# A change to a kernel

A Trainium2 kernel in Tile. Each change is traced through the code before it is run; then its result is given, and at the end why.

## The inputs

From the reference program:

~~~python
kernel_name = 'mk_conv_preact_d2_conv_nhwc32_825e79'
~~~

The reference program's inputs, by name, type and shape:

~~~text
x: float32 [16, 256, 32, 32]
L0_conv_pos_embedding: float32 [1, 1024, 256]
L0_conv_w_qkv: float32 [256, 384]
L0_conv_w_out: float32 [128, 256]
L0_conv_b_out: float32 [256]
L0_conv_w_ff1: float32 [256, 128]
L0_conv_b_ff1: float32 [128]
L0_conv_w_ff2: float32 [128, 256]
L0_conv_b_ff2: float32 [256]
L0_conv_g1: float32 [256]
L0_conv_beta1: float32 [256]
L0_conv_g2: float32 [256]
L0_conv_beta2: float32 [256]
L1_conv_rel_h: float32 [1, 256, 1, 32]
L1_conv_rel_w: float32 [1, 256, 32, 1]
L1_conv_gate_w: float32 [256, 256, 3]
L1_conv_gate_b: float32 [256]
L1_conv_in_proj_w: float32 [1024, 256]
L1_conv_conv_w: float32 [512, 1, 4]
L1_conv_conv_b: float32 [512]
L1_conv_x_proj_w: float32 [144, 512]
L1_conv_dt_proj_w: float32 [512, 16]
L1_conv_dt_proj_b: float32 [512]
L1_conv_A_log: float32 [512, 64]
L1_conv_D: float32 [512]
L1_conv_out_proj_w: float32 [256, 512]
~~~

## The kernel

This version passes the check below.

~~~python
from contextlib import ExitStack
from functools import partial
from itertools import chain, cycle
import concourse.bass as bass
import concourse.tile as tile
from concourse import mybir
from concourse._compat import with_exitstack
from concourse.bass import ds, ts
from concourse.masks import make_identity
F32 = mybir.dt.float32
BF16 = mybir.dt.bfloat16
AF = mybir.ActivationFunctionType
ALU = mybir.AluOpType
AX = mybir.AxisListType
PSUM = bass.MemoryType.PSUM
DRAM = bass.MemoryType.DRAM
P = 128
C = 256
KC = C // P
L = 1024
HL = 512
NG = 16
HEADS, DH = 4, 32
INNER = HEADS * DH
NJ = L // P
DI = 512
ND = DI // P
NS = 64
RANK = 16
CONV = 4
TB = 512
NT = L // TB
SLOTS = 16
UNITS = ND * NT * 4 * 8
_COLS = {}
_n = 0
for _name, _w in (
    ("b_out", KC), ("b_ff2", KC), ("g1", KC), ("beta1", KC), ("g2", KC), ("beta2", KC),
    ("b_ff1", 1), ("conv_b", ND), ("dt_b", ND), ("D", ND),
    ("conv_w", ND * CONV), ("rel_h", KC * 32), ("rel_w", KC * 32), ("A_log", ND * NS),
):
    _COLS[_name] = (_n, _w)
    _n += _w
NV = _n
@with_exitstack
def attention_then_scan_kernel(
    ctx: ExitStack,
    tc: tile.TileContext,
    x: bass.AP,
    pos: bass.AP,
    w_qk: bass.AP,
    w_v: bass.AP,
    w_out: bass.AP,
    w_ff1: bass.AP,
    w_ff2: bass.AP,
    w_gate: bass.AP,
    w_in: bass.AP,
    w_x: bass.AP,
    w_dt: bass.AP,
    w_o: bass.AP,
    gate_bias: bass.AP,
    vecs: bass.AP,
    out: bass.AP,
):
    nc = tc.nc
    B = x.shape[0]
    def pool(name, bufs, **kw):
        return ctx.enter_context(tc.tile_pool(name=name, bufs=bufs, **kw))
    const = pool("const", 1)
    wts = pool("wts", 1)
    wide = pool("wide", 10)
    half = pool("half", 4)
    ptp = pool("ptp", 4)
    small = pool("small", 2)
    dutp = pool("dutp", 7)
    blk = pool("blk", 2)
    hst = pool("hst", 1)
    dram = pool("dram", 2, space=DRAM)
    dram1 = pool("dram1", 1, space=DRAM)
    aps = pool("aps", 4, space=PSUM)
    yps = pool("yps", 1, space=PSUM)
    accp = pool("accp", 1, space=PSUM)
    mm = pool("mm", 2, space=PSUM)
    alone = cycle((mm, aps, aps))
    beside = {"scan": False}
    def psum(name, dims=P):
        src = mm if beside["scan"] else next(alone)
        return src.tile([P, HL], F32, name=name, tag="mm" if src is mm else "a")[:dims]
    def work(name, n=L):
        return wide.tile([P, L + 2 + CONV], F32, name=name, tag="wide")[:, :n]
    def hwork(name):
        return half.tile([P, HL], F32, name=name, tag="half")
    def hs(h):
        return ts(h, HL)
    vec = const.tile([P, NV], F32, name="vec")
    nc.sync.dma_start(vec, vecs)
    def col(name, i=0, n=1):
        o, w = _COLS[name]
        assert i + n <= w
        return vec[:, o + i : o + i + n]
    gate_b = const.tile([1, C], F32, name="gate_b")
    nc.sync.dma_start(gate_b, gate_bias)
    one_row = const.tile([1, P], F32, name="one_row")
    nc.vector.memset(one_row, 1.0)
    ident = const.tile([P, P], F32, name="ident")
    make_identity(nc, ident)
    avg = const.tile([P, P], F32, name="avg")
    nc.vector.memset(avg, 1.0 / C)
    eps = const.tile([P, 1], F32, name="eps")
    nc.vector.memset(eps, 1e-5)
    cwh = const.tile([P, ND * CONV], F32, name="cwh")
    nc.vector.tensor_scalar(cwh, col("conv_w", 0, ND * CONV), 0.5, None, ALU.mult)
    cbh = const.tile([P, ND], F32, name="cbh")
    nc.vector.tensor_scalar(cbh, col("conv_b", 0, ND), 0.5, None, ALU.mult)
    a_neg = work("a_neg", ND * NS)
    nc.scalar.activation(a_neg, col("A_log", 0, ND * NS), AF.Exp)
    nc.vector.tensor_scalar(a_neg, a_neg, -1.0, None, ALU.mult)
    acol = const.tile([P, DI // 2], F32, name="acol")
    a2 = work("a2", 2 * P).rearrange("p (j n i) -> p j n i", j=2, i=2)
    for k in range(ND):
        ps = psum("acol_ps")[:, :64].rearrange("p (q s) -> p q s", q=4)
        nc.vector.memset(a2, 0.0)
        for j in range(2):
            nc.vector.tensor_copy(a2[:, j, :, j], a_neg[:, ts(k, NS)])
        for j in range(2):
            nc.tensor.matmul(
                ps, a2[:, j].rearrange("p n i -> p (n i)"),
                ident.rearrange("p (q j s) -> p q j s", q=4, j=2)[:, :, j],
                start=(j == 0), stop=(j == 1),
            )
        nc.scalar.copy(acol[:, ts(k, 64)].rearrange("p (q s) -> p q s", q=4), ps)
    pick = const.tile([P, 8, NS, 2], BF16, name="pick")
    for e in range(2):
        some = ident[ds(64 * e, 48), ds(64 * e, 48)].rearrange("p (r j i) -> p r i j", r=3, j=2)
        one = work("one", 16).rearrange("p (i j) -> p i j", j=2)[ds(64 * e, 48)]
        nc.vector.tensor_tensor(one, some[:, 0], some[:, 1], ALU.add)
        nc.vector.tensor_tensor(one, one, some[:, 2], ALU.add)
        nc.vector.tensor_copy(
            pick[ds(64 * e, 48)], one.unsqueeze(2).to_broadcast([48, 8, NS, 2])
        )
    par = const.tile([P, 2], F32, name="par")
    for j in range(2):
        nc.vector.tensor_reduce(par[:, j : j + 1], ident[:, j:P:2], AX.X, ALU.add)
    turn = const.tile([P, 4, 2, 16], F32, name="turn")
    grid = ident.rearrange("p (m e j) -> p e j m", e=4, j=2)
    for e in range(4):
        nc.vector.tensor_copy(turn[:, e], grid[:, e])
    ones = dram1.tile([1, L], F32, name="ones", tag="ones")
    t = work("ones_s")[:1]
    nc.vector.memset(t, 1.0)
    nc.sync.dma_start(ones, t)
    rel = dram1.tile([C, L], F32, name="rel", tag="rel")
    for k in range(KC):
        t = work("rel_s").rearrange("p (i j) -> p i j", j=32)
        rh = col("rel_h", 32 * k, 32).unsqueeze(1).to_broadcast([P, 32, 32])
        rw = col("rel_w", 32 * k, 32).unsqueeze(2).to_broadcast([P, 32, 32])
        nc.vector.tensor_copy(t, rh)
        nc.vector.tensor_tensor(t, t, rw, ALU.add)
        nc.sync.dma_start(rel[ts(k, P), :], t)
    def weights(*specs):
        w = wts.tile([P, 4672], F32, name="w", tag="w")
        at, views, fetches = 0, [], []
        for src, k in specs:
            n = src.shape[-1]
            if k == 0:
                v = w[: src.shape[0], at : at + n]
                at += n
            else:
                v = w[:, at : at + k * n].rearrange("p (k e) -> p k e", k=k)
                src = src.rearrange("(k p) e -> p k e", p=P)
                at += k * n
            views.append(v)
            fetches.append(partial(nc.sync.dma_start, v, src))
        return views, fetches
    def along(steps, fetches):
        for share in steps:
            if fetches:
                fetches.pop(0)()
            yield share
        assert not fetches
    def grouped(ap):
        return ap.rearrange("p (h g t) -> p h g t", g=NG, t=2)
    def over_group(s):
        return s.unsqueeze(1).unsqueeze(3).to_broadcast([P, L // (2 * NG), NG, 2])
    def group_norm(src, dst):
        def sum_of(part, s, k):
            view = part.rearrange("p (h g t) -> p g h t", g=NG, t=2)
            nc.vector.tensor_reduce(s[:, k, :], view, AX.XY, ALU.add)
        def mean_of(s, name):
            m = psum(f"{name}_ps")[:, :NG]
            for k in range(KC):
                nc.tensor.matmul(m, avg, s[:, k, :], start=(k == 0), stop=(k == KC - 1))
            return m
        per = C / (C * L / NG)
        s = small.tile([P, KC, NG], F32, name="gn_s", tag="gn_s")
        sum_of(src[0], s, 0)
        yield 1.2
        sum_of(src[1], s, 1)
        m = mean_of(s, "gn_m")
        yield 1.2
        s = small.tile([P, KC, NG], F32, name="gn_q", tag="gn_s")
        qs = []
        nc.vector.tensor_scalar(m, m, per, None, ALU.mult)
        for k in range(KC):
            nc.vector.tensor_tensor(grouped(dst[k]), grouped(src[k]), over_group(m), ALU.subtract)
            q = work("gn_sq")
            nc.scalar.activation(q, dst[k], AF.Square)
            qs.append(q)
            yield 1.2
        sum_of(qs[0], s, 0)
        yield 1.2
        sum_of(qs[1], s, 1)
        del qs, q
        v = mean_of(s, "gn_v")
        yield 1.2
        nc.scalar.activation(v, v, AF.Ln, bias=eps, scale=per)
        nc.scalar.activation(v, v, AF.Exp, scale=-0.5)
        yield 1.5
        for k in range(KC):
            nc.vector.tensor_tensor(grouped(dst[k]), grouped(dst[k]), over_group(v), ALU.mult)
            yield 1.2
    def layer_norm(src, dst, g, b):
        def mean_of(parts, name):
            m = psum(name)
            for k in range(KC):
                nc.tensor.matmul(m, avg, parts[k], start=(k == 0), stop=(k == KC - 1))
            return m
        def centre(h, m):
            qs = []
            for k in range(KC):
                d = dst[k][:, hs(h)]
                nc.vector.tensor_tensor(d, src[k][:, hs(h)], m, ALU.subtract)
                q = hwork("ln_sq")
                nc.scalar.activation(q, d, AF.Square)
                qs.append(q)
            return qs
        m = mean_of([t[:, hs(0)] for t in src], "ln_m")
        yield 1
        q0 = centre(0, m)
        m = mean_of([t[:, hs(1)] for t in src], "ln_m")
        yield 1.2
        q1 = centre(1, m)
        vs = [mean_of(q0, "ln_v")]
        yield 1.2
        vs.append(mean_of(q1, "ln_v"))
        yield 1
        for v in vs:
            nc.scalar.activation(v, v, AF.Ln, bias=eps)
        for v in vs:
            nc.scalar.activation(v, v, AF.Exp, scale=-0.5)
        yield 2
        for h in range(2):
            for k in range(KC):
                d = dst[k][:, hs(h)]
                nc.vector.tensor_tensor(d, d, vs[h], ALU.mult)
                nc.scalar.activation(d, d, AF.Identity, bias=col(b, k), scale=col(g, k))
            yield 1.2
    state = [dict() for _ in range(B)]
    def fetch(to, src, k):
        t = work("xs")
        nc.sync.dma_start(t, src[ts(k, P), :])
        to.append(t)
    def fetches(to, src, n=KC):
        return [partial(fetch, to, src, k) for k in range(n)]
    def first_norm(b):
        xs, tok = [], []
        kept = state[b]["kept"] = dram.tile([C, L], F32, name="kept", tag="kept")
        if "x" in state[b]:
            xs = state[b].pop("x")
        else:
            for go in fetches(xs, x[b]):
                go()
            yield 0.7
        gn = [work("gn") for _ in range(KC)]
        yield from along(group_norm(xs, gn), fetches(tok, pos))
        for k in range(KC):
            nc.vector.tensor_tensor(tok[k], tok[k], gn[k], ALU.add)
            nc.sync.dma_start(kept[ts(k, P), :], tok[k])
            yield 1.4
    def attention_layer(b):
        (wqk_s, wv_s, wout_s, wff1_s, wff2_s), bring = weights(
            (w_qk, KC), (w_v, KC), (w_out, 1), (w_ff1, KC), (w_ff2, 1)
        )
        kept = state[b]["kept"]
        if "tok" not in state[b]:
            for go in fetches(state[b].setdefault("tok", []), kept):
                go()
            yield 1
        tok = state[b].pop("tok")
        xn = [work("xn") for _ in range(KC)]
        yield from along(layer_norm(tok, xn, "g1", "beta1"), bring)
        vv = []
        for g in range(2):
            t = work("vv").rearrange("p (j h e) -> p j h e", j=NJ // 2, h=HEADS)
            nc.vector.memset(t[:, :, :, DH:], 1.0)
            ps = psum("v_ps").rearrange("p (j e) -> p j e", j=NJ // 2)
            for j in range(NJ // 2):
                for k in range(KC):
                    nc.tensor.matmul(
                        ps[:, j, :], xn[k][:, ts(g * (NJ // 2) + j, P)], wv_s[:, k, :],
                        start=(k == 0), stop=(k == KC - 1),
                    )
            nc.scalar.copy(t[:, :, :, :DH], ps.rearrange("p j (h d) -> p j h d", h=HEADS))
            vv.append(t)
            yield 1
        def query_key(pair):
            qa, ka = work("qa"), work("ka")
            for e in range(2):
                nc.sync.dma_start(ka[2 * DH * e + DH : 2 * DH * e + DH + 1], ones)
            for hf in range(2):
                ps = psum("qk_ps")
                for k in range(KC):
                    nc.tensor.matmul(
                        ps, wqk_s[:, k, ts(pair, P)], xn[k][:, hs(hf)],
                        start=(k == 0), stop=(k == KC - 1),
                    )
                for e in range(2):
                    o = 2 * DH * e
                    nc.scalar.activation(
                        qa[o : o + DH, hs(hf)], ps[o : o + DH], AF.Copy, scale=DH**-0.5
                    )
                    nc.scalar.copy(ka[o : o + DH, hs(hf)], ps[o + DH : o + 2 * DH])
                    yield 1
            return qa, ka
        ao = sums = None
        av = None
        def evacuate(pair, hf, e):
            h, o = 2 * pair + e, 2 * DH * e
            nc.scalar.copy(ao[ts(h, DH), hs(hf)], av[o : o + DH])
            nc.scalar.copy(sums[ts(h, DH), hs(hf)], av[o + DH : o + 2 * DH])
        for pair in range(HEADS // 2):
            qa, ka = yield from query_key(pair)
            mx = small.tile([P, 2, NJ, 2], F32, name="mx", tag="mx")
            waiting = []
            def maxima():
                for s, e, c, hf in waiting:
                    nc.vector.tensor_reduce(mx[:, e, c, hf : hf + 1], s, AX.X, ALU.max)
                waiting.clear()
            for c in range(NJ):
                for hf in range(2):
                    maxima()
                    for e in range(2):
                        r = ds(2 * DH * e, DH)
                        s = psum("s_ps")
                        nc.tensor.matmul(s, qa[r, ts(c, P)], ka[r, hs(hf)], start=True, stop=True)
                        waiting.append((s, e, c, hf))
                    yield 1.1
            maxima()
            neg = small.tile([P, 2, NJ], F32, name="neg", tag="neg")
            nc.vector.tensor_reduce(neg, mx, AX.X, ALU.max, negate=True)
            for e in range(2):
                o = 2 * DH * e + DH
                for hf in range(2):
                    row = psum("row_ps", 1)
                    for c in range(NJ // 2):
                        i = hf * (NJ // 2) + c
                        nc.tensor.matmul(
                            row[:, ts(c, P)], neg[:, e, i : i + 1], ident, start=True, stop=True
                        )
                    nc.scalar.copy(qa[o : o + 1, hs(hf)], row)
                yield 1.2
            if pair == 0:
                ao, sums = work("ao"), work("sums")
            for hf in range(2):
                pts = []
                def values(j):
                    for e in range(2):
                        nc.tensor.matmul(
                            av[ts(e, 2 * DH)],
                            vv[j // (NJ // 2)][:, j % (NJ // 2), 2 * pair + e, :], pts[e],
                            start=(j == 0), stop=(j == NJ - 1),
                        )
                    pts.clear()
                for j in range(NJ):
                    scores = []
                    for e in range(2):
                        r = ds(2 * DH * e, DH + 1)
                        s = psum("st_ps")
                        nc.tensor.matmul(s, ka[r, ts(j, P)], qa[r, hs(hf)], start=True, stop=True)
                        scores.append(s)
                    if j == 1:
                        av = accp.tile([P, HL], F32, name="av", tag="av")
                    if pts:
                        values(j - 1)
                    for s in scores:
                        pt = ptp.tile([P, HL], F32, name="pt", tag="pt")
                        nc.scalar.activation(pt, s, AF.Exp)
                        pts.append(pt)
                    if j == 0 and hf == 1:
                        evacuate(pair, 0, 1)
                    yield 1.5
                values(NJ - 1)
                evacuate(pair, hf, 0)
                yield 1
            evacuate(pair, 1, 1)
            yield 1
        den = dram.tile([2, HEADS, L], F32, name="den", tag="den")
        nc.sync.dma_start(den[0], sums[::DH, :])
        few = small.tile([P, HEADS * L // P], F32, name="few", tag="few")
        rows = [den[i].rearrange("h (p c) -> (h p) c", c=HEADS * L // P) for i in range(2)]
        yield 0.6
        nc.sync.dma_start(few, rows[0])
        yield 0.6
        tok = []
        for go in fetches(tok, kept):
            go()
            yield 0.8
        yield 0.8
        nc.vector.reciprocal(few, few)
        yield 0.6
        nc.sync.dma_start(rows[1], few)
        yield 0.6
        for h in range(HEADS):
            nc.sync.dma_start(sums[ts(h, DH)], den[1, h : h + 1].partition_broadcast(DH))
            if h % 2 == 1:
                yield 0.8
        yield 0.8
        yield 0.8
        outs = []
        for hf in range(2):
            nc.vector.tensor_tensor(ao[:, hs(hf)], ao[:, hs(hf)], sums[:, hs(hf)], ALU.mult)
            for k in range(KC):
                for i, ps in outs:
                    if i == k:
                        t = tok[k][:, hs(0)]
                        nc.vector.scalar_tensor_tensor(t, ps, col("b_out", k), t, ALU.add, ALU.add)
            outs.clear()
            for k in range(KC):
                ps = psum("o_ps")
                nc.tensor.matmul(ps, wout_s[:, 0, ts(k, P)], ao[:, hs(hf)], start=True, stop=True)
                outs.append((k, ps))
            yield 1.5
        for k, ps in outs:
            t = tok[k][:, hs(1)]
            nc.vector.scalar_tensor_tensor(t, ps, col("b_out", k), t, ALU.add, ALU.add)
        del outs, ps
        yield 1.2
        xs = []
        xn = [work("xn2") for _ in range(KC)]
        yield from along(layer_norm(tok, xn, "g2", "beta2"), fetches(xs, x[b]))
        hdn = work("hdn")
        f1 = []
        for hf in range(2):
            nc.vector.tensor_tensor(xs[hf], xs[hf], tok[hf], ALU.add)
            ps = psum("f1_ps")
            for k in range(KC):
                nc.tensor.matmul(
                    ps, wff1_s[:, k, :], xn[k][:, hs(hf)], start=(k == 0), stop=(k == KC - 1)
                )
            f1.append(ps)
            yield 1.5
        for hf in range(2):
            nc.scalar.activation(hdn[:, hs(hf)], f1[hf], AF.Gelu, bias=col("b_ff1"))
        yield 2
        outs = []
        for hf in range(3):
            for k, ps in enumerate(outs):
                t = xs[k][:, hs(hf - 1)]
                nc.vector.scalar_tensor_tensor(t, ps, col("b_ff2", k), t, ALU.add, ALU.add)
            outs = []
            for k in range(KC if hf < 2 else 0):
                ps = psum("f2_ps")
                nc.tensor.matmul(ps, wff2_s[:, 0, ts(k, P)], hdn[:, hs(hf)], start=True, stop=True)
                outs.append(ps)
            yield 1.2
        state[b]["xs"] = xs
        state[b]["xr"] = dram.tile([C, L], F32, name="xr", tag="xr")
    def scan_inputs(b):
        st = state[b]
        (win_s, wg_s, wx_s, wdt_s), bring = weights(
            (w_in, KC), (w_gate.rearrange("c t o -> c (t o)"), KC), (w_x, ND), (w_dt, 0)
        )
        wg_s = wg_s.rearrange("p k (t o) -> p k t o", t=3)
        xs = st.pop("xs")
        xp = [work("xp", L + 2) for _ in range(KC)]
        body = [t[:, 1 : L + 1] for t in xp]
        for t in xp:
            nc.vector.memset(t[:, 0:1], 0.0)
            nc.vector.memset(t[:, L + 1 : L + 2], 0.0)
        rels = []
        yield from along(
            group_norm(xs, body),
            [partial(nc.sync.dma_start, st["xr"][ts(k, P), :], xs[k]) for k in range(KC)]
            + fetches(rels, rel) + bring,
        )
        del xs
        for k in range(KC):
            nc.vector.tensor_tensor(body[k], body[k], rels[k], ALU.add)
            yield 1.4
        del rels
        zs = dram.tile([DI, L], F32, name="zs", tag="zs")
        ready = []
        def finish_z():
            for d, hf, z, t, ps in ready:
                nc.vector.scalar_tensor_tensor(z[:, hs(hf)], t, 1.0, ps, ALU.add, ALU.mult)
                if hf == 1:
                    nc.sync.dma_start(zs[ts(d, P), :], z)
            ready.clear()
        for d in range(ND):
            z = work("z")
            for hf in range(2):
                finish_z()
                ps = psum("z_ps")
                for k in range(KC):
                    nc.tensor.matmul(
                        ps, win_s[:, k, ds(DI + d * P, P)], body[k][:, hs(hf)],
                        start=(k == 0), stop=(k == KC - 1),
                    )
                t = hwork("z_t")
                nc.scalar.activation(t, ps, AF.Tanh, scale=0.5)
                ready.append((d, hf, z, t, ps))
                yield 1
        del z, t, ps
        us, ups = [], []
        ud = dram.tile([DI, L], F32, name="ud", tag="ud")
        gs = dram.tile([C, L], F32, name="gs", tag="gs")
        def project(d, hf):
            if hf == 0:
                ups.append(work("up", L + CONV - 1))
                nc.vector.memset(ups[d][:, : CONV - 1], 0.0)
                us.append(work("u"))
            ps = psum("u_ps")
            for k in range(KC):
                nc.tensor.matmul(
                    ps, win_s[:, k, ts(d, P)], body[k][:, hs(hf)],
                    start=(k == 0), stop=(k == KC - 1),
                )
            last = d * CONV + CONV - 1
            nc.scalar.copy(ups[d][:, ds(CONV - 1 + hf * HL, HL)], ps)
            nc.scalar.activation(
                us[d][:, hs(hf)], ps, AF.Identity,
                bias=cbh[:, d : d + 1], scale=cwh[:, last : last + 1],
            )
        def tap(d, t):
            i = d * CONV + t
            u = us[d]
            nc.vector.scalar_tensor_tensor(
                u, ups[d][:, t : t + L], cwh[:, i : i + 1], u, ALU.mult, ALU.add
            )
        gates = {}
        def gate(o, hf, q):
            if (hf, q) == (0, 0):
                gates["g"] = work("g")
            if q == 0:
                gates["ps"] = psum("g_ps")
            g, ps = gates["g"], gates["ps"]
            first = o * HL + hf * 2 + q
            for i in range(3 * KC):
                k, t = divmod(i, 3)
                nc.tensor.matmul(
                    ps[:, ts(q, C)], xp[k][:, ds(first + t, P, 4)], wg_s[:, k, t, :],
                    start=(i == 0), stop=False,
                )
            nc.tensor.matmul(ps[:, ts(q, C)], one_row, gate_b, start=False, stop=True)
            if q == 1:
                nc.scalar.activation(g[:, hs(hf)], ps, AF.Tanh, scale=0.5)
                if hf == 1:
                    nc.sync.dma_start(gs[ts(o, P), :], g)
        finish_z()
        project(0, 0)
        yield 1
        project(0, 1)
        yield 1
        for d in range(ND):
            for t in range(2):
                tap(d, t)
                if d + 1 < ND:
                    project(d + 1, t)
                yield 1.6
            tap(d, 2)
            nc.scalar.activation(ups[d][:, :L], us[d], AF.Tanh)
            gate(d // 2, d % 2, 0)
            yield 1.6
            nc.vector.scalar_tensor_tensor(us[d], ups[d][:, :L], 1.0, us[d], ALU.add, ALU.mult)
            ups[d] = None
            nc.sync.dma_start(ud[ts(d, P), :], us[d])
            gate(d // 2, d % 2, 1)
            yield 1.6
        gates.clear()
        del xp, body
        dt, bc = work("dt"), work("bc")
        for hf in range(2):
            for dst, lo, n in ((dt, 0, RANK), (bc, RANK, 2 * NS)):
                ps = psum("x_ps", n)
                for d in range(ND):
                    nc.tensor.matmul(
                        ps, wx_s[:, d, lo : lo + n], us[d][:, hs(hf)],
                        start=(d == 0), stop=(d == ND - 1),
                    )
                nc.scalar.copy(dst[:n, hs(hf)], ps)
                yield 1.6
        rows = dram.tile([2 * NS, L], F32, name="rows", tag="rows")
        nc.sync.dma_start(rows, bc)
        dps = dram.tile([ND * 3 * P, L], BF16, name="dps", tag="dps")
        dus = dram.tile([ND * NT * P, TB], F32, name="dus", tag="dus")
        dpv = dps.rearrange("(k q e p x) t -> k p e q x t", k=ND, q=4, e=2, p=3)
        duv = dus.rearrange("(k t d) c -> k d t c", k=ND, t=NT)
        def begin(d, hf):
            ps = psum("d_ps")
            nc.tensor.matmul(ps, wdt_s[:, ts(d, P)], dt[:RANK, hs(hf)], start=True, stop=True)
            e = hwork("sp_e")
            nc.scalar.activation(e, ps, AF.Abs, bias=col("dt_b", d))
            nc.scalar.activation(e, e, AF.Exp, scale=-1.0)
            return ps, e
        def more(d, ps, e):
            s = hwork("sp_s")
            nc.scalar.activation(s, e, AF.Copy, bias=1.0)
            nc.scalar.activation(ps, ps, AF.Relu, bias=col("dt_b", d))
            return ps, e, s
        def rest(ps, e, s):
            nc.vector.scalar_tensor_tensor(ps, s, 1.0, ps, ALU.subtract, ALU.subtract)
            nc.vector.tensor_tensor(ps, ps, e, ALU.subtract)
        items = [begin(0, 0)]
        yield 1
        for d in range(ND):
            items = [more(d, *items[0]), begin(d, 1)]
            yield 1
            items[1] = more(d, *items[1])
            rest(*items[0])
            yield 1.4
            rest(*items[1])
            for ps, e, s in items:
                nc.scalar.activation(s, s, AF.Ln)
            yield 1.7
            pc = [ptp.tile([P, L], BF16, name="pc", tag="pt") for _ in range(3)]
            for hf, (ps, e, s) in enumerate(items):
                nc.vector.tensor_tensor(ps, s, ps, ALU.subtract)
                nc.scalar.copy(pc[0][:, hs(hf)], ps)
            yield 1.4
            du = work("du")
            for hf, (ps, e, s) in enumerate(items):
                nc.vector.tensor_tensor(du[:, hs(hf)], us[d][:, hs(hf)], ps, ALU.mult)
            nc.sync.dma_start(duv[d], du.rearrange("d (t c) -> d t c", t=NT))
            yield 1.4
            for hf, (ps, e, s) in enumerate(items):
                nc.vector.tensor_tensor(ps, ps, pc[0][:, hs(hf)], ALU.subtract)
                nc.scalar.copy(pc[1][:, hs(hf)], ps)
            yield 1.4
            for hf, (ps, e, s) in enumerate(items):
                nc.vector.tensor_tensor(pc[2][:, hs(hf)], ps, pc[1][:, hs(hf)], ALU.subtract)
            items, ps, e, s = [], None, None, None
            for p in range(3):
                for e in range(2):
                    nc.sync.dma_start(dpv[d, p, e], pc[p][e:P:2])
            if d + 1 < ND:
                items = [begin(d + 1, 0)]
            yield 1.4
        st.update(zs=zs, gs=gs, ud=ud, rows=rows, dps=dps, dus=dus)
        st["ys"] = dram.tile([DI, L], F32, name="ys", tag="ys")
        yield 1
    GATE = 26.6
    def gate_and_store(b):
        st = state[b]
        (wo_s,), bring = weights((w_o, ND))
        ys, us, zs, gs, xs = [], [], [], [], []
        come = [
            partial(fetch, to, st[name], d)
            for d in range(ND) for to, name in ((ys, "ys"), (us, "ud"), (zs, "zs"))
        ]
        come.insert(1, bring[0])
        for go in come[:4]:
            go()
            yield 0.7
        come = come[4:] + [
            partial(fetch, to, st[name], k) for k in range(KC) for to, name in ((gs, "gs"), (xs, "xr"))
        ]
        for d in range(ND):
            come.pop(0)()
            nc.vector.scalar_tensor_tensor(us[d], us[d], col("D", d), ys[d], ALU.mult, ALU.add)
            ys[d] = None
            yield 1.3
            come.pop(0)()
            nc.vector.tensor_tensor(us[d], us[d], zs[d], ALU.mult)
            zs[d] = None
            yield 1.3
            if d + 1 < ND:
                come.pop(0)()
                yield 0.7
        if b + 2 < B:
            come += fetches(state[b + 2].setdefault("tok", []), state[b + 2]["kept"])
        ready = []
        def finish():
            for o, hf, ps in ready:
                nc.vector.scalar_tensor_tensor(ps, gs[o][:, hs(hf)], 1.0, ps, ALU.add, ALU.mult)
                t = xs[o][:, hs(hf)]
                nc.vector.scalar_tensor_tensor(t, ps, 0.25, t, ALU.mult, ALU.add)
                if hf == 1:
                    nc.sync.dma_start(out[b, ts(o, P), :], xs[o])
            ready.clear()
        for o in range(KC):
            for hf in range(2):
                ps = psum("m_ps")
                for q in range(2):
                    first = o * HL + hf * 2 + q
                    for d in range(ND):
                        nc.tensor.matmul(
                            ps[:, ts(q, C)], us[d][:, ds(first, P, 4)], wo_s[:, d, :],
                            start=(d == 0), stop=(d == ND - 1),
                        )
                    if q == 0:
                        finish()
                    if come:
                        come.pop(0)()
                    yield 1.1
                ready.append((o, hf, ps))
        finish()
        del ps
        yield 1
        st.clear()
    units = [
        (b, t, k, q, i)
        for b in range(B) for t in range(NT) for k in range(ND) for q in range(4) for i in range(8)
    ]
    blocks, loaded, decays = {}, {}, {}
    now = {}
    def load(n):
        b, t, k, q, i = units[n]
        st = state[b]
        if (k, q, i) == (0, 0, 0):
            bt = blk.tile([P, TB], F32, name="bt", tag="bt")
            ct = blk.tile([P, TB], F32, name="ct", tag="ct")
            for v, lo in ((bt, 0), (ct, NS)):
                src = st["rows"][lo : lo + NS, ts(t, TB)]
                nc.sync.dma_start(v, src.unsqueeze(1).to_broadcast([NS, 2, TB]))
            blocks[b, t] = {"bt": bt, "ct": ct}
        if i == 0:
            pieces = blk.tile([P, TB], BF16, name="pieces", tag="pieces")
            for e in range(2):
                src = st["dps"][ds(((k * 4 + q) * 2 + e) * 48, 48), ts(t, TB)]
                nc.sync.dma_start(pieces[ds(64 * e, 48)], src)
            blocks[b, t, k, q] = pieces
        du = dutp.tile([P, 2, TB], F32, name="dub", tag="dub")
        src = st["dus"][ts(k * NT + t, P)].rearrange(
            "(q j i e) c -> q i j (e c)", q=4, j=2, i=8
        )[q, i]
        nc.sync.dma_start(
            du.rearrange("p e c -> p (e c)"),
            src.unsqueeze(0).to_broadcast([NS, 2, 2 * TB]),
        )
        loaded[n] = du
    def inputs(n):
        b, t = units[n][:2]
        for e in range(2):
            v = loaded[n][:, e, :]
            nc.gpsimd.tensor_tensor(v, v, blocks[b, t]["bt"], ALU.mult)
    def decay(n):
        b, t, k, q, i = units[n]
        pieces = blocks[b, t, k, q]
        decays[n] = [aps.tile([P, TB], F32, name="a", tag="a") for _ in range(2)]
        for e in (1, 0):
            a, r = decays[n][e], ds(64 * e, 48)
            w = pick[r, i].rearrange("p n j -> p (n j)")
            nc.tensor.matmul(a, w, pieces[r], start=True, stop=True)
        for e, a in enumerate(decays[n]):
            at = 64 * k + 16 * q + 2 * i + e
            nc.scalar.activation(a, a, AF.Exp, scale=acol[:, at : at + 1])
    def scan(n, e):
        b, t, k, q, i = units[n]
        if (i, e) == (0, 0):
            if (t, k, q) == (0, 0, 0):
                now["last"] = blk.tile([P, DI // 2], F32, name="last", tag="last")
            now["h", q % 2] = hst.tile([P, SLOTS, TB], F32, name=f"h{q % 2}", tag=f"h{q % 2}")
        at = 64 * k + 16 * q + 2 * i + e
        first = now["last"][:, at : at + 1] if t else 0.0
        nc.vector.tensor_tensor_scan(
            now["h", q % 2][:, 2 * i + e, :], decays[n][e], loaded[n][:, e, :], first,
            ALU.mult, ALU.add,
        )
        if e == 1:
            del decays[n], loaded[n]
    def spread_c(b, t):
        if t == 0:
            now["cd"] = hst.tile([P, TB // 16, P], F32, name="cd", tag="cd")
            nc.gpsimd.memset(now["cd"], 0.0)
        ct = blocks[b, t]["ct"].rearrange("p (a c e) -> p a c e", c=4, e=4)
        for c in range(4):
            for j in range(2):
                nc.scalar.activation(
                    now["cd"][:, :, 40 * c + j : 40 * c + j + 7 : 2], ct[:, :, c],
                    AF.Identity, scale=par[:, j : j + 1],
                )
    def outputs(b, t, k, q):
        if (k, q) == (0, 0):
            now["yb"] = yps.tile([P, HL], F32, name="yb", tag="yb")
            nc.vector.memset(now["yb"][:, 256:], 0.0)
        cd, yb, hbuf = now["cd"], now["yb"], now["h", q % 2]
        out4 = yb[:, 256:].rearrange("p (j a m e) -> p a e j m", a=2, j=2, e=4)
        if t == 0:
            nc.scalar.copy(now["last"][:, ds(64 * k + 16 * q, 16)], hbuf[:, :, TB - 1])
        for half in range(2):
            for s in range(4):
                for c in range(4):
                    for g in range(4):
                        at = 128 * s + 64 * half + 16 * g + 4 * c
                        nc.tensor.matmul(
                            yb[ts(g, 32), ts(s, 64)],
                            cd[:, at // 16, ts(c, 32)], hbuf[:, :, at : at + 4],
                            start=(c == 0), stop=(c == 3),
                        )
                if s == 1:
                    yield
            y2 = blk.tile([P, 256], F32, name="y2", tag="y2")
            nc.scalar.copy(y2, yb[:, :256])
            yield
            for e in range(4):
                for s in range(4):
                    nc.tensor.matmul(
                        out4[32 * s : 32 * s + 16, half, e],
                        y2[:, 64 * s + e : 64 * s + 64 : 4], turn[:, e],
                        start=True, stop=True,
                    )
            if half == 0:
                yield
        yo = blk.tile([P, 256], F32, name="yo", tag="yo")
        nc.scalar.copy(yo, yb[:, 256:])
        yield
        to = state[b]["ys"][ds(k * P + 32 * q, 32), ts(t, TB)].rearrange(
            "(j i) (s c) -> s i j c", j=2, s=4
        )
        for s in range(4):
            nc.sync.dma_start(
                to[s], yo[32 * s : 32 * s + 16].rearrange("p (j c) -> p j c", j=2)
            )
    def prepare(b):
        return chain(first_norm(b), attention_layer(b), scan_inputs(b))
    steps = sum(prepare(0))
    AHEAD, LEAD = 6, 4
    beside["scan"] = True
    for n in range(AHEAD):
        load(n)
    for n in range(LEAD):
        inputs(n)
    for n in range(2):
        decay(n)
    running = []
    side, rate, due = iter(()), 0.0, 0.0
    for n, (b, t, k, q, i) in enumerate(units):
        at = n % UNITS
        if at == 0:
            parts = [prepare(b + 1)] if b + 1 < B else []
            total = steps * len(parts)
            if b > 0:
                parts = [first_norm(b + 1), gate_and_store(b - 1), attention_layer(b + 1), scan_inputs(b + 1)]
                if b + 1 == B:
                    parts = parts[1:2]
                total += GATE
            side = chain(*parts)
            rate, due = total / (UNITS - AHEAD - 3), 0.0
        if at == UNITS - AHEAD:
            for _ in side:
                pass
            if b + 2 < B:
                for go in fetches(state[b + 2].setdefault("x", []), x[b + 2]):
                    go()
        if n + AHEAD < len(units):
            load(n + AHEAD)
        if n + LEAD < len(units):
            inputs(n + LEAD)
        scan(n, 0)
        scan(n, 1)
        if n + 2 < len(units):
            decay(n + 2)
        if at >= (1 if b + 1 < B else 8):
            due += rate
            while due > 0.0:
                due -= next(side, 1e9)
        for g in list(running):
            if next(g, g) is g:
                running.remove(g)
        if i == 0 and n > 0:
            g = outputs(*units[n - 1][:4])
            next(g)
            running.append(g)
        if (k, q, i) == (0, 0, 6):
            spread_c(b, t)
    for g in running:
        for _ in g:
            pass
    for _ in outputs(*units[-1][:4]):
        pass
    beside["scan"] = False
    for _ in gate_and_store(B - 1):
        pass
    last = {}
    order = mybir.DependencyInfo(mybir.DependencyClass.NoSync, mybir.DependencyReason.DATA)
    queues = (
        mybir.EngineType.PE, mybir.EngineType.Activation,
        mybir.EngineType.DVE, mybir.EngineType.Pool,
    )
    for ins in list(nc.cur_bb.bb.instructions):
        if ins.engine in queues:
            if ins.engine in last:
                tc.add_manual_dep(ins, last[ins.engine], order, reason="program order")
            last[ins.engine] = ins.name
def kernel(**inputs):
    import numpy as np
    import concourse.bacc as bacc
    from concourse.bass_utils import run_bass_kernel_spmd
    a0 = {k[8:]: np.asarray(v) for k, v in inputs.items() if k.startswith("L0_conv_")}
    a1 = {k[8:]: np.asarray(v) for k, v in inputs.items() if k.startswith("L1_conv_")}
    x = np.asarray(inputs["x"])
    B = x.shape[0]
    def by_part(v, k):
        return v.reshape(k, P, -1).transpose(1, 0, 2).reshape(P, -1)
    qkv = a0["w_qkv"].reshape(C, 3, HEADS, DH)
    parts = {
        "b_out": by_part(a0["b_out"], KC), "b_ff2": by_part(a0["b_ff2"], KC),
        "g1": by_part(a0["g1"], KC), "beta1": by_part(a0["beta1"], KC),
        "g2": by_part(a0["g2"], KC), "beta2": by_part(a0["beta2"], KC),
        "b_ff1": by_part(a0["b_ff1"], 1),
        "conv_b": by_part(a1["conv_b"], ND), "dt_b": by_part(a1["dt_proj_b"], ND),
        "D": by_part(a1["D"], ND), "conv_w": by_part(a1["conv_w"], ND),
        "rel_h": by_part(a1["rel_h"], KC), "rel_w": by_part(a1["rel_w"], KC),
        "A_log": by_part(a1["A_log"], ND),
    }
    arrays = {
        "x": x.reshape(B, C, L),
        "pos": a0["pos_embedding"][0].T,
        "w_qk": qkv[:, :2].transpose(0, 2, 1, 3).reshape(C, 2 * INNER),
        "w_v": qkv[:, 2].reshape(C, INNER),
        "w_out": a0["w_out"],
        "w_ff1": a0["w_ff1"],
        "w_ff2": a0["w_ff2"],
        "w_gate": a1["gate_w"].transpose(1, 2, 0),
        "w_in": a1["in_proj_w"].T,
        "w_x": a1["x_proj_w"].T,
        "w_dt": a1["dt_proj_w"].T,
        "w_o": a1["out_proj_w"].T,
        "gate_bias": a1["gate_b"][None],
        "vecs": np.concatenate([parts[n] for n in _COLS], axis=1),
    }
    arrays = {f"in_{k}_dram": np.ascontiguousarray(v) for k, v in arrays.items()}
    nc = bacc.Bacc("TRN2", target_bir_lowering=False, num_devices=1)
    args = [
        nc.dram_tensor(k, v.shape, mybir.dt.from_np(v.dtype), kind="ExternalInput").ap()
        for k, v in arrays.items()
    ]
    args.append(nc.dram_tensor("out_0_dram", (B, C, L), F32, kind="ExternalOutput").ap())
    with tile.TileContext(nc) as tc:
        attention_then_scan_kernel(tc, *args)
    r = run_bass_kernel_spmd(nc, [arrays], core_ids=[0])
    return r.results[0]["out_0_dram"].reshape(x.shape)
~~~

## The check

Each version is built for the chip and then run in the instruction-level simulator with its race detector on. The run must end, and the outputs must be finite and agree with the reference within bounds. A version can fail by a data race, a semaphore race, a deadlock, NaN or inf, wrong values, a read of memory that it has not written, or a refusal by the build. The simulator fills memory that was never written with NaN and refuses most reads of bytes that still belong to an earlier tile. Tile gives a tile its slot at its first write; tiles of one tag take their slots in the order in which the code first writes them, while other ready work may be reordered; a deadlock over slots is found when the kernel is built. The race detector takes semaphore waits and drains, with what follows from them, as order. Queue order serves between TensorE's matmuls and transposes, except in the row-tile case below; on another engine it does not order a compute instruction's write after an earlier compute instruction's read, whatever the distance. It also counts as data races, when nothing orders them, two engines on one PSUM bank and 32-partition quadrant, reads included; two matmuls from different row tiles of one tiling mode into one bank and quadrant; and two Pool instructions in which different Q7 cores both read or both write the same 16 partitions, the cores being counted from each operand's start partition. A wait on an engine's compute instruction covers its earlier compute instructions. Most reads of SBUF or PSUM bytes last written under another tensor's name are refused, padding included.

## Change 1, to the kernel above

~~~diff
--- before.py
+++ after.py
@@ -92,8 +92,9 @@
         return half.tile([P, HL], F32, name=name, tag="half")
     def hs(h):
         return ts(h, HL)
-    vec = const.tile([P, NV], F32, name="vec")
-    nc.sync.dma_start(vec, vecs)
+    NC = NV - ND * NS
+    vec = const.tile([P, NC], F32, name="vec")
+    nc.sync.dma_start(vec, vecs[:, :NC])
     def col(name, i=0, n=1):
         o, w = _COLS[name]
         assert i + n <= w
@@ -113,7 +114,8 @@
     cbh = const.tile([P, ND], F32, name="cbh")
     nc.vector.tensor_scalar(cbh, col("conv_b", 0, ND), 0.5, None, ALU.mult)
     a_neg = work("a_neg", ND * NS)
-    nc.scalar.activation(a_neg, col("A_log", 0, ND * NS), AF.Exp)
+    nc.sync.dma_start(a_neg, vecs[:, NC:])
+    nc.scalar.activation(a_neg, a_neg, AF.Exp)
     nc.vector.tensor_scalar(a_neg, a_neg, -1.0, None, ALU.mult)
     acol = const.tile([P, DI // 2], F32, name="acol")
     a2 = work("a2", 2 * P).rearrange("p (j n i) -> p j n i", j=2, i=2)
@@ -281,6 +283,13 @@
         (wqk_s, wv_s, wout_s, wff1_s, wff2_s), bring = weights(
             (w_qk, KC), (w_v, KC), (w_out, 1), (w_ff1, KC), (w_ff2, 1)
         )
+        def bring_qk():
+            for k in range(KC):
+                src = w_qk[ts(k, P), :].rearrange("p (h s e) -> s p h e", h=HEADS, s=2)
+                for i in range(2):
+                    to = wqk_s[:, k, ts(i, P)].rearrange("p (h e) -> p h e", h=HEADS)
+                    nc.sync.dma_start(to, src[i])
+        bring[0] = bring_qk
         kept = state[b]["kept"]
         if "tok" not in state[b]:
             for go in fetches(state[b].setdefault("tok", []), kept):
@@ -289,6 +298,64 @@
         tok = state[b].pop("tok")
         xn = [work("xn") for _ in range(KC)]
         yield from along(layer_norm(tok, xn, "g1", "beta1"), bring)
+        q4, k4 = work("q4"), work("k4")
+        qas, kas = [], []
+        def spaced(to, src, pair):
+            t = work("sp")
+            for e in range(2):
+                nc.sync.dma_start(t[ds(2 * DH * e, DH)], src[ts(2 * pair + e, DH)])
+            to.append(t)
+        for i, (t, scale) in enumerate(((q4, DH**-0.5), (k4, 1.0))):
+            for hf in range(2):
+                ps = psum("qk_ps")
+                for k in range(KC):
+                    nc.tensor.matmul(
+                        ps, wqk_s[:, k, ts(i, P)], xn[k][:, hs(hf)], start=(k == 0), stop=(k == KC - 1)
+                    )
+                nc.scalar.activation(t[:, hs(hf)], ps, AF.Copy, scale=scale)
+                yield 1
+        mx = small.tile([P, 2, 2 * NJ, 2], F32, name="mx", tag="mx")
+        waiting = []
+        def maxima():
+            for s, g, c, hf in waiting:
+                nc.vector.tensor_reduce(mx[:, g, c, hf : hf + 1], s, AX.X, ALU.max)
+            waiting.clear()
+        def against(pair, e):
+            o = 2 * DH * e + DH
+            nc.sync.dma_start(kas[pair][o : o + 1], ones)
+        to_space = [
+            partial(spaced, to, src, pair)
+            for pair in range(HEADS // 2) for to, src in ((qas, q4), (kas, k4))
+        ] + [partial(against, pair, e) for pair in range(HEADS // 2) for e in range(2)]
+        for c in range(2 * NJ):
+            for hf in range(2):
+                maxima()
+                for g in range(2):
+                    waiting.append((psum("s_ps"), g, c, hf))
+                for h in range(HEADS):
+                    g, e = divmod(h, 2)
+                    r = ts(h, DH)
+                    nc.tensor.matmul(
+                        waiting[g][0][ts(e, 64)], q4[r, ts(c, 64)], k4[r, hs(hf)],
+                        start=True, stop=True,
+                    )
+                if to_space:
+                    to_space.pop(0)()
+                yield 1.1
+        maxima()
+        del q4, k4, to_space
+        neg = small.tile([P, HEADS * NJ], F32, name="neg", tag="neg")
+        nc.vector.tensor_reduce(neg, mx.rearrange("p g c k -> p (g c) k"), AX.X, ALU.max, negate=True)
+        ps = psum("neg_ps", HEADS * NJ)[:, :P]
+        nc.tensor.matmul(ps, neg, ident, start=True, stop=True)
+        yield 1.2
+        negt = small.tile([P, P], F32, name="negt", tag="negt")[: HEADS * NJ]
+        nc.scalar.copy(negt, ps)
+        for h in range(HEADS):
+            pair, e = divmod(h, 2)
+            o = 2 * DH * e + DH
+            nc.sync.dma_start(qas[pair][o : o + 1], negt[ts(pair, 2 * NJ), ts(e, 64)])
+        yield 0.7
         vv = []
         for g in range(2):
             t = work("vv").rearrange("p (j h e) -> p j h e", j=NJ // 2, h=HEADS)
@@ -303,25 +370,6 @@
             nc.scalar.copy(t[:, :, :, :DH], ps.rearrange("p j (h d) -> p j h d", h=HEADS))
             vv.append(t)
             yield 1
-        def query_key(pair):
-            qa, ka = work("qa"), work("ka")
-            for e in range(2):
-                nc.sync.dma_start(ka[2 * DH * e + DH : 2 * DH * e + DH + 1], ones)
-            for hf in range(2):
-                ps = psum("qk_ps")
-                for k in range(KC):
-                    nc.tensor.matmul(
-                        ps, wqk_s[:, k, ts(pair, P)], xn[k][:, hs(hf)],
-                        start=(k == 0), stop=(k == KC - 1),
-                    )
-                for e in range(2):
-                    o = 2 * DH * e
-                    nc.scalar.activation(
-                        qa[o : o + DH, hs(hf)], ps[o : o + DH], AF.Copy, scale=DH**-0.5
-                    )
-                    nc.scalar.copy(ka[o : o + DH, hs(hf)], ps[o + DH : o + 2 * DH])
-                    yield 1
-            return qa, ka
         ao = sums = None
         av = None
         def evacuate(pair, hf, e):
@@ -329,36 +377,7 @@
             nc.scalar.copy(ao[ts(h, DH), hs(hf)], av[o : o + DH])
             nc.scalar.copy(sums[ts(h, DH), hs(hf)], av[o + DH : o + 2 * DH])
         for pair in range(HEADS // 2):
-            qa, ka = yield from query_key(pair)
-            mx = small.tile([P, 2, NJ, 2], F32, name="mx", tag="mx")
-            waiting = []
-            def maxima():
-                for s, e, c, hf in waiting:
-                    nc.vector.tensor_reduce(mx[:, e, c, hf : hf + 1], s, AX.X, ALU.max)
-                waiting.clear()
-            for c in range(NJ):
-                for hf in range(2):
-                    maxima()
-                    for e in range(2):
-                        r = ds(2 * DH * e, DH)
-                        s = psum("s_ps")
-                        nc.tensor.matmul(s, qa[r, ts(c, P)], ka[r, hs(hf)], start=True, stop=True)
-                        waiting.append((s, e, c, hf))
-                    yield 1.1
-            maxima()
-            neg = small.tile([P, 2, NJ], F32, name="neg", tag="neg")
-            nc.vector.tensor_reduce(neg, mx, AX.X, ALU.max, negate=True)
-            for e in range(2):
-                o = 2 * DH * e + DH
-                for hf in range(2):
-                    row = psum("row_ps", 1)
-                    for c in range(NJ // 2):
-                        i = hf * (NJ // 2) + c
-                        nc.tensor.matmul(
-                            row[:, ts(c, P)], neg[:, e, i : i + 1], ident, start=True, stop=True
-                        )
-                    nc.scalar.copy(qa[o : o + 1, hs(hf)], row)
-                yield 1.2
+            qa, ka = qas[pair], kas[pair]
             if pair == 0:
                 ao, sums = work("ao"), work("sums")
             for hf in range(2):
~~~

### Trace

Step 1. The hunks in order.
- `vec` shrinks to `NC = NV - ND * NS` columns.
- `a_neg` is filled by DMA from `vecs[:, NC:]`, then exponentiated in place.
- `bring_qk` replaces the first weight fetch and splits `w_qk` into a q half and a k half.
- New before `vv`: `q4`, `k4`, four "sp" tiles (tag wide), `mx` [P,2,16,2], scores of M=64 from four 32-row groups, `neg` [P,32], PSUM `neg_ps`, `negt` (new tag in `small`), and DMAs into the bias rows.
- `query_key`, the per-pair maxima and the row matmuls go; the pair loop takes `qas[pair], kas[pair]`.

Step 2. Does the split of `vec` keep columns aligned? The widths are 12 + 1 + 4 + 4 + 4 + 16 + 64 + 64 = 169, then A_log 256, so NV = 425. NC = 169 is A_log's offset, since `_COLS` lists it last and the host concatenates in that order. `vecs[:, 169:]` is [128,256], the shape of `work("a_neg", 256)`. The only reader of `col("A_log"...)` was the replaced line. The activation follows the DMA on the same tile, so Tile gives it a wait.

Step 3. Weights. Host columns are h*64 + s*32 + e. `"p (h s e) -> s p h e"` gives `src[i]` as [128,4,32], and the destination `wqk_s[:, k, ts(i, P)]` viewed as (h e) is also [128,4,32]. All 256 columns of each k are written by i = 0, 1. q of head h lands at columns 32h, k of head h at 128 + 32h. `bring[0]` stays one callable, so the count in `along` is unchanged.

Step 4. `q4`, `k4`. Each gets two halves of 512 columns from a K=256 accumulation in one bank. The scale is DH**-0.5 for q and 1.0 for k. Both [128,1024] views are whole before any DMA or matmul reads them.

Step 5. Spaced tiles. `spaced` copies partitions 32(2·pair+e) to 64e. The list holds q pair 0, k pair 0, q pair 1, k pair 1, then four `against` calls: 8 entries against 32 trips. `kas[pair]` therefore exists before `against`, and every entry is popped before `del to_space`. Rows 32 and 96 of ka get ones. Later matmuls read `ds(64e, 33)`, so rows 33..63 and 97..127 are never read.

Step 6. Score matmuls, first trip c=0, hf=0. Head 0: rows 0..31, bank g0, partitions 0..63. Head 1: rows 32..63, g0, partitions 64..127. Head 2: rows 64..95, g1, 0..63. Head 3: rows 96..127, g1, 64..127. Do different row tiles meet in one bank and quadrant? Heads 0 and 1 share a bank but use quadrants 0-1 and 2-3. The Trainium skill's PSUM page measures the collision between row tiles per bank × quadrant, and `first_mm` clears only the quadrants written, so `start=True` of head 1 leaves head 0 alone. Heads 0 and 2 use different banks. An operand start at 96 is among the starts 0/32/64/96 that the Trainium skill's TensorE page allows, and output starts 0 and 64 match column tiles.

Step 7. Reuse of those banks. Trip c=0, hf=1 begins with `maxima()`, which reads both tiles in full; only then are two new PSUM tiles requested. With `mm` at two slots, the next matmuls wait for the DVE reduces, which themselves waited for both matmuls of their tile. The middle trip c=8 repeats this, and the last, c=15, hf=1, is closed by the `maxima()` after the loop. No slot cycle results. `aps` stays with the scan because `beside["scan"]` selects `mm`.

Step 8. Maxima layout. mx[p, g, c, hf] with p = 64e + i holds head 2g+e, query 64c+i, and c reaches 15, inside 16. `neg` column 16g + c is the negated maximum over hf. The matmul with `neg` as lhsT [128,32] and `ident` gives [32,128]: row 16g+c, column 64e+i. `negt[ts(pair,16), ts(e,64)]` read row by row gives query 64c+i of head 2·pair+e, in order, into `qas[pair][o:o+1]`. The source is [16,64] and the destination [1,1024]. Does the builder demand equal shapes? `nc.sync.dma_start(rel[ts(k, P), :], t)` pairs [128,1024] with [128,32,32], and `dma_start(v, ...[NS, 2, TB])` splits even the partition dim, so equal element counts serve here. On the source, partitions come from dim 0 alone, as required.

Step 9. Was the bias row ordered by anything removed? The ScalarE row copy is gone; the DMA waits for the `negt` copy, and the `st_ps` matmuls read row o of the same tile, so Tile adds the DMA wait. Values agree with before: q scaled, minus the row maximum, against ones.

Step 10. Wide slots, 10. The old pair 1 would have needed 12 if unused `tok` and `xn` still held slots (tok, xn, vv, ao, sums, two qa, two ka), so slots go by last access. New peak: xn 2, q4 and k4 2, spaced 4 = 8. Then xn 2, spaced 4, vv 2 = 8; then spaced 4, vv 2, ao and sums 2 = 8. No deadlock is found. The x prefetch is consumed in `first_norm`, before this layer.

Step 11. SBUF bytes per partition, padded to 32. Constants other than vec: 1024+512+512+512+32+64+32+1024+2048+32+512 = 6304; vec 676 pads to 704. wts 18688. wide 10·4128 = 41280. half 8192. ptp 8192. small 2·(128+256+128+128+512) = 2304. dutp 28672. blk 2·8192 = 16384. hst 2·32768+16384 = 81920. Total 212640, against about 208 KiB (about 212,800): about 200 bytes remain. The old total was 212256. Without the smaller `vec` it would be 213664, over the limit; the second hunk closes that.

Step 12. Python names. `del q4, k4` is legal even if the comprehension closes over q4. `ps` is bound before the later `del outs, ps`. `t` is rebound by `vv`. No use of `query_key` remains.

Step 13. Weighing. No certain fault was found. The riskiest new access is four row tiles writing two banks, closed by `waiting[g][0][ts(e, 64)]`, which keeps row tiles of one bank in separate quadrants. The remaining doubts are the margin of about 200 bytes and builder acceptance of a 32×64 tile at row 96. The forecast is a pass.

Verdict before the run: it passes the check (chance of passing: 83 in 100).

### Result

The version passed the check. It also gave the right result on a Trainium2 chip.

## Why change 1 passed

A near version failed with a data race:

~~~text
PsumBankConflict: PSUM bank conflict (core 0): PE WRITE(s_ps_289) and the earlier PE WRITE(s_ps_289) both use PSUM bank 3, partitions 0-31, and nothing orders them: the earlier instruction is PE instruction #29 and engine PE is only synchronized with PE instructions through #26. PSUM collision: two Tensor Engine matmuls from different row tiles (stationary operands at SBUF partitions 0 and 32, tiling mode 32x128) write the same PSUM bank quadrant (partitions 0-127 and 0-127) without ordering. The PE array runs different row tiles of one tiling mode concurrently; on trn2 this is NRT error 1004 (PSUM_COLLISION) at 4 or more fp32 columns per matmul and silently wrong sums at 1-2 columns.
[cut]
~~~

From that version to this one (the hunks that bear on the fault; one other is left out):

~~~diff
--- before.py
+++ after.py
@@ -315,38 +315,36 @@
                 nc.scalar.activation(t[:, hs(hf)], ps, AF.Copy, scale=scale)
                 yield 1
-        mx = hst.tile([P, HEADS, NJ, 4], F32, name="mx", tag="mx")
+        mx = small.tile([P, 2, 2 * NJ, 2], F32, name="mx", tag="mx")
         waiting = []
         def maxima():
-            for s, g, c, kq in waiting:
-                nc.vector.tensor_reduce(
-                    mx[:, ts(g, 2), c, kq], s.rearrange("p (h t) -> p h t", h=2), AX.X, ALU.max
-                )
+            for s, g, c, hf in waiting:
+                nc.vector.tensor_reduce(mx[:, g, c, hf : hf + 1], s, AX.X, ALU.max)
             waiting.clear()
+        def against(pair, e):
+            o = 2 * DH * e + DH
+            nc.sync.dma_start(kas[pair][o : o + 1], ones)
         to_space = [
             partial(spaced, to, src, pair)
             for pair in range(HEADS // 2) for to, src in ((qas, q4), (kas, k4))
-        ]
-        for c in range(NJ):
-            for kq in range(4):
+        ] + [partial(against, pair, e) for pair in range(HEADS // 2) for e in range(2)]
+        for c in range(2 * NJ):
+            for hf in range(2):
                 maxima()
                 for g in range(2):
-                    waiting.append((psum("s_ps"), g, c, kq))
+                    waiting.append((psum("s_ps"), g, c, hf))
                 for h in range(HEADS):
+                    g, e = divmod(h, 2)
                     r = ts(h, DH)
                     nc.tensor.matmul(
-                        waiting[h // 2][0][:, ts(h % 2, 256)], q4[r, ts(c, P)],
-                        k4[r, ts(kq, 256)], start=True, stop=True,
+                        waiting[g][0][ts(e, 64)], q4[r, ts(c, 64)], k4[r, hs(hf)],
+                        start=True, stop=True,
                     )
-                if c == 0:
+                if to_space:
                     to_space.pop(0)()
-                elif c < 3 and kq % 2 == 0:
-                    pair, e = divmod(2 * (c - 1) + kq // 2, 2)
-                    o = 2 * DH * e + DH
-                    nc.sync.dma_start(kas[pair][o : o + 1], ones)
                 yield 1.1
         maxima()
         del q4, k4, to_space
         neg = small.tile([P, HEADS * NJ], F32, name="neg", tag="neg")
-        nc.vector.tensor_reduce(neg, mx.rearrange("p h c k -> p (h c) k"), AX.X, ALU.max, negate=True)
+        nc.vector.tensor_reduce(neg, mx.rearrange("p g c k -> p (g c) k"), AX.X, ALU.max, negate=True)
         ps = psum("neg_ps", HEADS * NJ)[:, :P]
         nc.tensor.matmul(ps, neg, ident, start=True, stop=True)
~~~

The riskiest place is `waiting[g][0][ts(e, 64)], q4[r, ts(c, 64)], k4[r, hs(hf)]`. Four heads start at SBUF partitions 0, 32, 64 and 96, so they are four row tiles that the PE array may run at once, and they share two PSUM tiles.

The near version wrote `waiting[h // 2][0][:, ts(h % 2, 256)]`. Heads 0 and 1 took different columns of one bank but all 128 partitions. The message names this pair: row partitions 0 and 32, both writing `s_ps_289`, bank 3, partitions 0-127, with nothing ordering them. Disjoint columns do not separate them.

The passing line gives each head 64 query columns and all 512 key columns of its half. Head e of a tile then writes partitions 64e to 64e+63, quadrants 0-1 or 2-3. Heads of different g have different tiles, hence different banks. `maxima()` reads both tiles before the next pair is requested.

The deciding rule is in both the message and the PSUM page of the Trainium skill: different row tiles of one tiling mode may not write one bank and quadrant unordered. The original kernel also used row tiles, at 0 and 64, but gave each matmul its own `s = psum("s_ps")`.

The trace in hindsight. The forecast was right. Step 6 decided it: heads 0 and 1 share a bank in quadrants 0-1 and 2-3, and heads 0 and 2 are in different banks. Recounted and holding: 169 and 425 columns in step 2, 8 `to_space` entries against 32 trips in step 5, the [16,64] source in step 8, and 212640 bytes with about 200 left in step 11.

Step 7 is false in "`aps` stays with the scan": during `prepare(0)` the score tiles come from `alone`, which cycles through `mm` and twice `aps`; the words hold only once `beside["scan"]` is true. Step 10 calls `xn` unused in the old pair 1, but `query_key(1)` still read it there; only `tok` was unused. Step 11 credits the second hunk with closing the SBUF excess, but the first hunk shrinks `vec`; the second only moves the A_log columns to a DMA into `a_neg`.

The result settles both doubts of step 13, the margin and the 32×64 tile at row 96, and the unequal DMA shapes of step 8, which rested on analogy with other lines.

To carry over. When a change packs K=32 matmuls of one tiling mode from different SBUF start partitions into a shared PSUM tile with nothing ordering them, check that each row tile writes its own bank or its own 32-partition quadrants; separate columns of one bank do not suffice.
